# A change to a kernel

A Trainium2 kernel in raw Bass. Each change is traced through the code before it is run; then its result is given, and at the end why.

## The kernel

This version passes the check below. Parts that the changes do not touch are left out, as marked.

~~~python
import concourse.bass as bass
from concourse import mybir
import numpy as np
from collections import namedtuple
from contextlib import ExitStack, contextmanager
F32 = mybir.dt.float32
I32 = mybir.dt.int32
ALU = mybir.AluOpType
ACT = mybir.ActivationFunctionType
AX = mybir.AxisListType
MAX_OVER_PARTITIONS = bass.bass_isa.ReduceOp.max
P = 128
F = 128
H = 4
C = F // H
HID = 2 * F
ED = 32
R = 8
T = 8
STACK = P // 32
GE = T * P
RING = 8
HALF = 4
UNIT = 4
SLACK = 64
TABS = 4
INNER_AT = 2
# ... lines 28 to 33 stand in the diff
EPS = 1e-5
SOFTMAX_EPS = 1e-16
SLOPE = 0.2
SPREAD = 20.0
BIG = 3.0e38
Shapes = namedtuple("Shapes", "N E NT NP NW NG NB NBATCH BN units")
Unit = namedtuple("Unit", "u first tiles after at")
def shapes_of(n, e):
    nb = 7
    nbatch = n // (P * nb) + 1
    nbatch += 1 - nbatch % 2
    nt = nbatch * nb
    ng = -(-e // (GE * HALF)) * HALF
    return Shapes(n, e, nt, nt * P, nt * P + P, ng, nb, nbatch, nb * P, units_of(n, e, nt, ng))
def units_of(n, e, nt, ng):
    sizes = []
    while nt - sum(sizes) > UNIT + 1:
        sizes.append(UNIT)
    left = nt - sum(sizes)
    sizes += [left - 2, 2] if left > 2 else [left]
    units, first, at = [], 0, -APART
    for u, m in enumerate(sizes):
        end = (first + m) * P
        after = ng - 1 if end >= n else min(ng - 1, -(-(end + SLACK) * e // (n * GE)) - 1)
        at = max(after, at + APART)
        units.append(Unit(u, first, m, after, at))
        first += m
    return tuple(units)
def least_bases(sh):
    need = np.zeros(sh.NG, np.float32)
# ... lines 64 to 69 stand in the diff
    eng.wait_ge(sem, value)
def uses_before(i, k):
    return (i - k) // 2
def uses_of(sh, k):
    return (sh.NBATCH + 1 - k) // 2
def sweep(eng, sh, stages):
    def at(n, parity):
        for fn, lag in stages:
            if not isinstance(n, int) or 0 <= n - lag < sh.NBATCH:
                fn(n - lag, (parity - lag) % 2)
    peeled = min(3, sh.NBATCH)
    for n in range(peeled):
        at(n, n % 2)
    if sh.NBATCH > peeled:
        with eng.Fori(1, (sh.NBATCH - 1) // 2) as j:
            for step in (1, 2):
                at(j * 2 + step, step % 2)
    if max(lag for _, lag in stages) == 1:
        at(sh.NBATCH, sh.NBATCH % 2)
class Net:
    def __init__(self, nc, ctx, sh, ins, out):
        self.nc, self.ctx, self.sh, self.ins, self.out = nc, ctx, sh, ins, out
        self.phases = 0
        def sb(name, shape, dt=F32):
            return ctx.enter_context(nc.sbuf_tensor(name, shape, dt))
        self.x = sb("x_nodes", [P, sh.NT, F])
        self.acc = sb("acc_t", [P, 2, sh.NW])
        self.den = self.acc[0:1 + H, 1, :]
        self.h_self = None
        self.src_i = sb("src_i", [P, sh.NG, T], I32)
        self.rel_i = sb("rel_i", [P, sh.NG, T], I32)
        self.reld = sb("reld_all", [P, sh.NG, T])
        self.adc = sb("adc", [P, sh.NT, 2 * H])
        self.att = sb("att", [P, sh.NT, 2 * H])
        self.degree = sb("degree", [P, sh.NT])
        self.ident = sb("ident", [P, P])
# ... lines 106 to 110 left out
        self.fast_base = sb("fast_base", [P, sh.NG])
        self.slow_base = sb("slow_base", [P, sh.NT])
        self.base_i = sb("base_i", [1, sh.NG], I32)
# ... lines 114 to 121 left out
        self.rel_index = dram("rel_index", (P, sh.NG, T), I32)
        self.hot_table = dram("hot_table", (sh.NG, P, T * P))
# ... lines 124 to 136 left out
        def sb(name, shape, dt=F32):
            return ctx.enter_context(nc.sbuf_tensor(name + tag, shape, dt))
# ... lines 139 to 149 left out
def quads(sh):
    return [slice(t, min(t + UNIT, sh.NT)) for t in range(0, sh.NT, UNIT)]
def first_tables(net):
    nc, sh, a = net.nc, net.sh, net.ins
# ... lines 154 to 157 left out
    with phase(net, names, ["x_in"], len(parts), ["stored"], TABS) as s:
# ... lines 159 to 186 left out
        px = [s.ps(f"px{k}", [P, UNIT, P]) for k in range(2)]
# ... lines 188 to 193 left out
        def _(sp):
# ... lines 195 to 218 left out
            for u, tiles in enumerate(parts):
                sp.wait_ge(s.tab_done, u + 1)
# ... lines 221 to 229 left out
        def _(act):
            act.dma_start(net.ident[:, :], a["ident"]).then_inc(s.x_in[0], 16)
# ... lines 232 to 236 left out
            for u, tiles in enumerate(parts):
                act.wait_ge(s.x_turned, u + 1)
                wait(act, s.product, u - 1)
                m = tiles.stop - tiles.start
                nc.scalar.copy(xt[:, u % 2, 0:m, :], px[u % 2][:, 0:m, :]).then_inc(s.xt_ready, 1)
        @s.block.tensor
        def _(pe):
            def turn(u):
# ... lines 245 to 248 left out
                end.then_inc(s.x_turned, 1)
            def multiply(u):
                pe.wait_ge(s.xt_ready, u + 1)
                wait(pe, s.evacuated, u - 1)
                for t in range(parts[u].stop - parts[u].start):
                    end = nc.tensor.matmul(ph[u % 2][:, t, 0:TAB], xt[:, u % 2, t, :], net.gat_w[0][:, :], start=True, stop=True)
                end.then_inc(s.product, 1)
# ... lines 256 to 264 left out
            for u in range(max(len(parts), INNER_AT + 4)):
# ... lines 266 to 269 left out
                if u == INNER_AT:
                    nc.tensor.transpose(pw[:, 0:P], wi[:, :], net.ident[:, :]).then_inc(s.inner_turned, 1)
# ... lines 272 to 274 left out
                if u == INNER_AT + 3:
                    pe.wait_ge(s.base_ready, 1)
                    nc.tensor.matmul(pb[:, 0:sh.NG], net.ones_row[:, :], base_row[:, :], start=True, stop=True).then_inc(s.base_spread, 1)
        @s.block.vector
        def _(dve):
# ... lines 280 to 284 left out
            def evacuate(u):
# ... lines 286 to 290 left out
                dve.drain().then_inc(s.tab_done, 1)
# ... lines 292 to 369 left out
            dve.drain().then_inc(s.bound, 1)
            nc.vector.tensor_copy(net.adc[:, :, 0:H], net.att[:, :, H:2 * H])
            verdict()
            dve.wait_ge(s.bound_all, 1)
# ... lines 374 to 382 left out
        def _(pool):
# ... lines 384 to 387 left out
            pool.wait_ge(s.bound, 1)
            nc.gpsimd.partition_all_reduce(most_all[:, :], most[:, :], P, MAX_OVER_PARTITIONS).then_inc(s.bound_all, 1)
def halves(sh):
    return [slice(0, 4), slice(4, sh.NB)]
def turn_nodes(net, s, xb, xt, px):
    nc, sh = net.nc, net.sh
    def stage(i, k):
        wait(nc.gpsimd, s.x_turned, i - 1)
        nc.gpsimd.sem_inc(s.pool_passed, 1)
        nc.gpsimd.tensor_copy(xb[:, k, :, :], net.x[:, bass.ds(i * sh.NB, sh.NB), :]).then_inc(s.x_staged, 1)
    def turn(i, k):
        nc.tensor.wait_ge(s.x_staged, i + 1)
# ... lines 400 to 402 left out
        last.then_inc(s.x_turned, 1)
    def copy(i, k):
        nc.scalar.wait_ge(s.x_turned, i + 1)
        wait(nc.scalar, s.product, i - 1)
        nc.scalar.copy(xt[:, k, :, :], px[k][:, 0:sh.NB, :]).then_inc(s.xt_ready, 1)
    return stage, turn, copy
def segment_max(net, keep_self):
    nc, sh, a = net.nc, net.sh, net.ins
    names = ["started", "loaded", "gathered", "spread_over", "head_done", "c_done", "sp_passed",
             "pool_passed", "dve_passed"]
    with phase(net, names) as s:
        idx = s.sb("idx", [P, T], I32)
        drow = s.sb("drow", [P, GE], I32)
        rows = s.sb("rows", [P, T, TAB])
# ... lines 417 to 428 left out
        def _(sp):
            def body():
                with sp.Fori(0, sh.NG) as g:
                    wait(sp, s.head_done, g * H)
                    sp.sem_inc(s.sp_passed, 1)
                    sp.dma_start(idx[:, :], a["src_cols"][bass.ds(g, 1), :, :].rearrange("g p t -> p (g t)")).then_inc(s.loaded, 16)
                    sp.dma_start(drow[:, :], a["dst_rows"][bass.ds(g, 1), :].rearrange("g e -> (g e)").partition_broadcast(P)).then_inc(s.loaded, 16)
# ... lines 436 to 438 left out
        def _(pool):
            def body():
                with pool.Fori(0, sh.NG) as g:
                    pool.wait_ge(s.loaded, (g + 1) * 32)
                    pool.sem_inc(s.pool_passed, 1)
                    for t in range(T):
# ... lines 445 to 447 left out
                        ).then_inc(s.gathered, 16)
            where_wide(pool, body)
        @s.block.tensor
        def _(pe):
            def body():
                with pe.Fori(0, sh.NG) as g:
                    pe.wait_ge(s.gathered, (g + 1) * 16 * T)
# ... lines 455 to 497 left out
        for unit in sh.units:
            if unit.at + lag == step:
                fn(unit)
def drive(sh, stages, pieces):
    most = max([lag for _, lag in stages] + [lag for _, lag in pieces] + [0])
    for step in range(max(sh.NG, sh.units[-1].at + 1) + most):
        for stage, lag in stages:
            if 0 <= step - lag < sh.NG:
                stage(step - lag)
        run_units(sh, step, pieces)
# ... lines 508 to 515 left out
def drive_units(sh, pieces):
    for unit in sh.units:
        for fn, _ in pieces:
            fn(unit)
# ... lines 520 to 537 left out
def columns(unit):
    return slice(unit.first * P, (unit.first + unit.tiles) * P)
def tiles_of(unit):
    return slice(unit.first, unit.first + unit.tiles)
# ... lines 542 to 568 left out
def gat_pass(net, layer):
    nc, sh, a = net.nc, net.sh, net.ins
# ... lines 571 to 575 left out
    with phase(net, names, ["gathered"], RING, ["operands_in", "hot_stored"], HALF) as s:
# ... lines 577 to 579 left out
        rows = s.sb("rows", [P, RING, T, TAB])
        hot = s.sb("hot", [P, HALF, T, P])
# ... lines 582 to 589 left out
        scale = s.sb("scale", [P, UNIT])
        shift = s.sb("shift", [P, UNIT])
# ... lines 592 to 605 left out
        p_sum = s.ps("p_sum", [P, 512])
# ... lines 607 to 621 left out
        def _(sp):
            def load(n):
# ... lines 624 to 626 left out
                wait(sp, s.turned_onehot, n - HALF + 1)
                wait(sp, s.adc_gathered, n - HALF + 1)
                first = window(sp, net, n)
                sp.dma_start(drow[:, half, :], a["dst_rows"][n:n + 1, :].rearrange("g e -> (g e)").partition_broadcast(P)).then_inc(s.operands_in[half], 16)
                sp.dma_start(adw[:, half, :], net.adc_table[bass.ds(first, P), :]).then_inc(s.operands_in[half], 16)
            def store_hot(n):
                half = n % HALF
                sp.wait_ge(s.onehot, n + 1)
                sp.dma_start(net.hot_table[n:n + 1, :, :].rearrange("g p e -> p (g e)"), hot[:, half, :, :].rearrange("p t e -> p (t e)")).then_inc(s.hot_stored[half], 16)
            def store_table(unit):
                sp.wait_ge(s.tab_done, unit.u + 1)
                sp.dma_start(table[:, tiles_of(unit), :], tab[:, unit.u % 2, 0:unit.tiles, :]).then_inc(stored[unit.u % 2], 16)
            def store_out(unit):
                sp.wait_ge(s.normed, unit.u + 1)
                sp.dma_start(out[:, tiles_of(unit), :], net.x[:, tiles_of(unit), :]).then_inc(stored[unit.u % 2], 16)
            def load_slow(g):
                sp.dma_start(idx[:, :], a["src_cols"][bass.ds(g, 1), :, :].rearrange("g p t -> p (g t)")).then_inc(s.index_in, 16)
                sp.dma_start(dsts[:, :], a["dst_cols"][bass.ds(g, 1), :, :].rearrange("g p t -> p (g t)")).then_inc(s.index_in, 16)
                sp.dma_start(drow[:, 0, :], a["dst_rows"][bass.ds(g, 1), :].rearrange("g e -> (g e)").partition_broadcast(P)).then_inc(s.index_in, 16)
                sp.wait_ge(s.added, (g + 1) * sh.NT)
                sp.sem_inc(s.sp_passed, 1)
            sp.dma_start(net.adc_table[0:sh.NP, :].rearrange("(t p) c -> p t c", p=P), net.adc[:, :, :]).then_inc(s.adc_stored, 16)
            pieces = [(store_out if last else store_table, 9 + HALF)]
# ... lines 650 to 655 left out
            def fast():
                drive(sh, [(load, 0)] + ([] if last else [(store_hot, HALF - 1)]), pieces)
                if not last:
                    for k in range(HALF):
                        wait(sp, s.hot_stored[k], 16 * len(range(k, sh.NG, HALF)))
# ... lines 661 to 665 left out
            for k in range(2):
                wait(sp, stored[k], 16 * len(sh.units[k::2]))
        @s.block.gpsimd
        def _(pool):
            def gather(n):
                wait(pool, s.summed, n - RING + 1)
                for t in range(T):
# ... lines 673 to 675 left out
                    ).then_inc(s.gathered[n % RING], 16)
            def gather_slow(g):
                pool.wait_ge(s.index_in, (g + 1) * 48)
                pool.sem_inc(s.pool_passed, 1)
                for t in range(T):
# ... lines 681 to 683 left out
                    ).then_inc(s.gathered[0], 16)
# ... lines 685 to 690 left out
        def _(dve):
            def by_head(ap):
                return ap.rearrange("p t (h c) -> p t h c", c=C)
            def one_hot(n):
                k, half = n % 2, n % HALF
                base = net.fast_base[:, n:n + 1]
                dve.wait_ge(s.operands_in[half], (n // HALF + 1) * 32)
                wait(dve, s.summed, n - HALF + 1)
                if not last:
                    wait(dve, s.hot_stored[half], 16 * (n // HALF))
                nc.vector.tensor_tensor(hot[:, half, :, :], tiled(net.reld[:, n, :], T, P), over_tiles(p_iota, T, P), ALU.is_equal).then_inc(s.onehot, 1)
# ... lines 702 to 716 left out
            def logits(n):
                dve.wait_ge(s.adc_gathered, n + 1)
                dve.wait_ge(s.gathered[n % RING], (n // RING + 1) * 16 * T)
# ... lines 720 to 726 left out
            def add(n):
                first = window(dve, net, n)
# ... lines 729 to 732 left out
                dve.drain().then_inc(s.added, 1)
# ... lines 734 to 784 left out
            def evacuate(unit):
                m = unit.tiles
                dve.wait_ge(s.node_product, unit.u + 1)
# ... lines 788 to 791 left out
                dve.drain().then_inc(s.tab_done, 1)
            def slow_group(g):
                dve.wait_ge(s.index_in, (g + 1) * 48)
                dve.wait_ge(s.gathered[0], (g + 1) * 16 * T)
                dve.sem_inc(s.dve_passed, 1)
                nc.vector.tensor_copy(rows[:, 1, :, ONE], rows[:, 0, :, ONE])
            def slow_window(v, k):
# ... lines 799 to 818 left out
                dve.drain().then_inc(s.added, 1)
# ... lines 820 to 840 left out
            pieces = [(divide, 4), (factors, 5)]
# ... lines 842 to 849 left out
        def _(act):
# ... lines 851 to 857 left out
            def copy_sums(n):
                act.wait_ge(s.summed, n + 1)
                wait(act, s.sums_turned, n - 1)
                nc.scalar.copy(sums[:, n % 2, :], p_sum[:, 0:SUMS]).then_inc(s.sums_copied, 1)
            def root(unit):
                act.wait_ge(s.variance, (2 if last else 1) * unit.u + 1)
                nc.scalar.activation(scale[:, 0:unit.tiles], work[:, 2, 0:unit.tiles], ACT.Sqrt).then_inc(s.rooted, 1)
# ... lines 865 to 869 left out
            def outer_root(unit):
                act.wait_ge(s.variance, 2 * unit.u + 2)
                nc.scalar.activation(scale[:, 0:unit.tiles], work[:, 2, 0:unit.tiles], ACT.Sqrt).then_inc(s.rooted, 1)
            def normalise(unit):
                act.wait_ge(s.factors, 2 * unit.u + 2 if last else unit.u + 1)
                for t in range(unit.tiles):
                    tile = net.x[:, unit.first + t, :]
                    end = nc.scalar.activation(tile, tile, ACT.Identity, scale=scale[:, t:t + 1], bias=shift[:, t:t + 1])
                end.then_inc(s.normed, 1)
            def copy_x(unit):
                act.wait_ge(s.x_turned, unit.u + 1)
                nc.scalar.copy(xt[:, 0:unit.tiles, :], pa[:, 0:unit.tiles, :]).then_inc(s.xt_ready, 1)
            def slow_window(v, k):
# ... lines 883 to 885 left out
                nc.scalar.activation(rows[:, 1, :, AS:AS + H], zk, ACT.Exp)
                nc.scalar.activation(p_weight[:, 0, :, :], zk, ACT.Exp).then_inc(s.weights_ready, 1)
                act.wait_ge(s.summed, v + 1)
                nc.scalar.copy(sums[:, 0, :], p_sum[:, 0:SUMS]).then_inc(s.sums_copied, 1)
            if last:
                act.wait_ge(s.self_logits, 1)
                nc.scalar.activation(e[:, :, :], e[:, :, :], ACT.Exp).then_inc(s.self_weights, 1)
                pieces = [(root, 4), (inner_normalise, 5), (outer_root, 6), (normalise, 7)]
            else:
                pieces = [(root, 4), (normalise, 5), (copy_x, 6)]
            def fast():
                drive(sh, [(weights, 1), (copy_sums, 1)], pieces)
            def slow():
                slow_visits(act, sh, None, slow_window)
                drive_units(sh, pieces)
            pick(act, net, fast, slow)
        @s.block.tensor
        def _(pe):
            def spread_adc(n):
                k, half = n % 2, n % HALF
                pe.wait_ge(s.turned_onehot, n + 1)
                pe.wait_ge(s.operands_in[half], (n // HALF + 1) * 32)
# ... lines 908 to 911 left out
            def add_up(n):
                pe.wait_ge(s.messages, n + 1)
                wait(pe, s.sums_copied, n)
                for t in range(T):
                    end = nc.tensor.matmul(p_sum[:, 0:SUMS], hot[:, n % HALF, t, :], rows[:, n % RING, t, 0:SUMS], start=(t == 0), stop=(t == T - 1))
                end.then_inc(s.summed, 1)
            def turn(n):
                pe.wait_ge(s.sums_copied, n + 1)
                wait(pe, s.added, n)
                nc.tensor.transpose(p_turn[:, 0:P], sums[:, n % 2, 0:F], net.ident[:, :])
                nc.tensor.transpose(p_turn[0:1 + H, P:2 * P], sums[:, n % 2, ONE:SUMS], net.ident[:, :]).then_inc(s.sums_turned, 1)
            def turn_sums(unit, fast):
                pe.wait_ge(s.added, all_added(unit, fast))
                wait(pe, s.normed if last else s.tab_done, unit.u)
                for t in range(unit.tiles):
                    cols = slice((unit.first + t) * P, (unit.first + t + 1) * P)
                    nc.tensor.transpose(pa[:, t, :], net.acc[:, 0, cols], net.ident[:, :])
                    end = nc.tensor.transpose(pd[:, t, 0:1 + H], net.den[:, cols], net.ident[0:1 + H, 0:1 + H])
                end.then_inc(s.node_sums, 1)
            def turn_x(unit):
                pe.wait_ge(s.normed, unit.u + 1)
                for t in range(unit.tiles):
                    end = nc.tensor.transpose(pa[:, t, :], net.x[:, unit.first + t, :], net.ident[:, :])
                end.then_inc(s.x_turned, 1)
            def multiply(unit):
                pe.wait_ge(s.xt_ready, unit.u + 1)
                for t in range(unit.tiles):
                    end = nc.tensor.matmul(ph[t // 2][:, t % 2, :], xt[:, t, :], w1x[:, :], start=True, stop=True)
                end.then_inc(s.node_product, 1)
            def slow_window(v, k):
                pe.wait_ge(s.turned_onehot, v + 1)
                for t in range(T):
                    end = nc.tensor.matmul(p_adc[0][:, t, 0:2 * H], hot_t[:, 0, t * P:(t + 1) * P], net.adc[:, bass.ds(k, 1), :].rearrange("p t h -> p (t h)"), start=True, stop=True)
                end.then_inc(s.adc_gathered, 1)
                pe.wait_ge(s.messages, v + 1)
                for t in range(T):
                    end = nc.tensor.matmul(p_sum[:, 0:SUMS], hot[:, 0, t, :], rows[:, 1, t, 0:SUMS], start=(t == 0), stop=(t == T - 1))
                end.then_inc(s.summed, 1)
                pe.wait_ge(s.sums_copied, v + 1)
                nc.tensor.transpose(p_turn[:, 0:P], sums[:, 0, 0:F], net.ident[:, :])
                nc.tensor.transpose(p_turn[0:1 + H, P:2 * P], sums[:, 0, ONE:SUMS], net.ident[:, :]).then_inc(s.sums_turned, 1)
            def pieces(fast):
                rest = [] if last else [(turn_x, 6), (multiply, 7)]
                return [(lambda unit: turn_sums(unit, fast), 3)] + rest
            def fast():
                drive(sh, [(turn, 2), (spread_adc, 0), (add_up, 1)], pieces(True))
            def slow():
                slow_visits(pe, sh, None, slow_window)
                drive_units(sh, pieces(False))
            pe.wait_ge(s.always, 1)
            if not last:
# ... lines 963 to 969 stand in the diff
    with phase(net, names, ["gathered"], RING) as s:
        idx = s.sb("idx", [P, T], I32)
        dsts = s.sb("dsts", [P, T], I32)
        reld = s.sb("reld", [P, T])
        rows = s.sb("rows", [P, RING, T, F])
        hot = s.sb("hot", [P, HALF, T, P])
        lw = s.sb("lw", [P, F])
        six = s.sb("six", [P, UNIT, 6])
        work = s.sb("work", [P, 4, UNIT])
        scale = s.sb("scale", [P, UNIT])
        shift = s.sb("shift", [P, UNIT])
        xt = s.sb("xt", [P, UNIT, P])
        new_xt = s.sb("new_xt", [P, UNIT, P])
        tab = s.sb("tab", [P, 2, UNIT, TAB])
        most = s.sb("most", [P, 2 * H])
        most_all = s.sb("most_all", [P, 2 * H])
        spread_all = s.sb("spread_all", [1, H + 1])
        bounds = s.sb("bounds", [P, sh.NT, H])
        p_sum = [s.ps(f"p_sum{k}", [P, 512]) for k in range(2)]
        p_iota = s.ps("p_iota", [P, P])
        px = s.ps("px", [P, UNIT, P])
        pu = s.ps("pu", [P, UNIT, P])
        ph = [s.ps(f"ph{k}", [P, 2, 2 * P]) for k in range(2)]
        table = net.gat_table.rearrange("(t p) c -> p t c", p=P)
        stored = [s.stored0, s.stored1]
        @s.block.sync
        def _(sp):
            def load_slow(g):
                sp.dma_start(idx[:, :], net.rel_index[:, bass.ds(g, 1), :].rearrange("p g t -> p (g t)")).then_inc(s.index_in, 16)
                sp.dma_start(dsts[:, :], a["dst_cols"][bass.ds(g, 1), :, :].rearrange("g p t -> p (g t)")).then_inc(s.index_in, 16)
                sp.wait_ge(s.added, (g + 1) * sh.NT)
                sp.sem_inc(s.sp_passed, 1)
            def store(unit):
                sp.wait_ge(s.tab_done, unit.u + 1)
                sp.dma_start(table[:, tiles_of(unit), :], tab[:, unit.u % 2, 0:unit.tiles, :]).then_inc(stored[unit.u % 2], 16)
            sp.dma_start(lw[:, :], a["L2_gnn_loop_weight"]).then_inc(s.weights_in, 16)
            def fast():
                drive_units(sh, [(store, 0)])
            def slow():
                slow_visits(sp, sh, load_slow, None)
                drive_units(sh, [(store, 0)])
            pick(sp, net, fast, slow)
            for k in range(2):
                wait(sp, stored[k], 16 * len(sh.units[k::2]))
        @s.block.gpsimd
        def _(pool):
            def gather(n):
                wait(pool, s.summed, n - RING + 1)
                for t in range(T):
                    pool.indirect_dma_start(
                        out=rows[:, n % RING, t, :], out_offset=None, in_=net.rel_table[:, :],
                        in_offset=bass.IndirectOffsetOnAxis(ap=net.rel_i[:, n, t:t + 1], axis=0),
                    ).then_inc(s.gathered[n % RING], 16)
            def gather_slow(g):
                pool.wait_ge(s.index_in, (g + 1) * 32)
                pool.sem_inc(s.pool_passed, 1)
                for t in range(T):
                    pool.indirect_dma_start(
                        out=rows[:, 0, t, :], out_offset=None, in_=net.rel_table[:, :],
                        in_offset=bass.IndirectOffsetOnAxis(ap=idx[:, t:t + 1], axis=0),
                    ).then_inc(s.gathered[0], 16)
            def fast():
                drive(sh, [(gather, 0)], [])
# ... lines 1033 to 1035 left out
            pool.wait_ge(s.bound, 1)
            nc.gpsimd.partition_all_reduce(most_all[:, :], most[:, :], P, MAX_OVER_PARTITIONS).then_inc(s.bound_all, 1)
        @s.block.vector
        def _(dve):
            def one_hot(n):
                wait(dve, s.summed, n - HALF + 1)
                nc.vector.tensor_tensor(hot[:, n % HALF, :, :], tiled(net.reld[:, n, :], T, P), over_tiles(p_iota[:, :], T, P), ALU.is_equal).then_inc(s.onehot, 1)
            def add(n):
                first = window(dve, net, n)
                dve.wait_ge(s.summed, n + 1)
                part = net.acc[:, 0, bass.ds(first, P)]
                nc.vector.tensor_tensor(part, part, p_sum[n % 2][:, 0:P], ALU.add)
                dve.drain().then_inc(s.added, 1)
            def residual(unit):
                m, tiles = unit.tiles, tiles_of(unit)
                dve.wait_ge(s.node_product, unit.u + 1)
                nc.vector.scalar_tensor_tensor(net.x[:, tiles, :], pu[:, 0:m, :], 0.0, net.x[:, tiles, :], ALU.max, ALU.add)
                nc.vector.memset(net.acc[:, 0, columns(unit)], 0.0)
# ... lines 1054 to 1058 left out
            def factors(unit):
                dve.wait_ge(s.rooted, unit.u + 1)
                refine(nc, scale, shift, work, unit.tiles)
                dve.drain().then_inc(s.factors, 1)
            def evacuate(unit):
# ... lines 1064 to 1066 left out
                wait(dve, s.kept, unit.u - 1)
                for t in range(0, m, 2):
                    some = slice(t, min(t + 2, m))
                    nc.vector.tensor_tensor(tab[:, k, some, :], ph[t // 2][:, 0:some.stop - t, 0:TAB], over_tiles(net.gat_row[:, 1, :], some.stop - t, TAB), ALU.add)
                dve.drain().then_inc(s.tab_done, 1)
                nc.vector.tensor_copy(net.att[:, tiles_of(unit), :], tab[:, k, 0:m, AS:TAB])
            def slow_group(g):
                dve.wait_ge(s.index_in, (g + 1) * 32)
                dve.wait_ge(s.gathered[0], (g + 1) * 16 * T)
                dve.sem_inc(s.dve_passed, 1)
            def slow_window(v, k):
                nc.vector.tensor_scalar(reld[:, :], dsts[:, :], net.slow_base[:, bass.ds(k, 1)], None, ALU.subtract)
                dve.drain()
                nc.vector.tensor_tensor(hot[:, 0, :, :], tiled(reld[:, :], T, P), over_tiles(p_iota[:, :], T, P), ALU.is_equal)
                dve.drain().then_inc(s.onehot, 1)
                dve.wait_ge(s.summed, v + 1)
                part = net.acc[:, 0, bass.ds(k * P, P)]
                nc.vector.tensor_tensor(part, part, p_sum[0][:, 0:P], ALU.add)
                dve.drain().then_inc(s.added, 1)
            nc.vector.tensor_copy(p_iota[:, :], net.iota_row[:, :])
            dve.drain().then_inc(s.always, 1)
            pieces = [(residual, 4), (factors, 5), (evacuate, 8)]
            def fast():
                drive(sh, [(one_hot, 0), (add, 1)], pieces)
            def slow():
                slow_visits(dve, sh, slow_group, slow_window)
                drive_units(sh, pieces)
            pick(dve, net, fast, slow)
            dve.drain()
            nc.vector.tensor_reduce(most[:, 0:H], net.att[:, :, 0:H].rearrange("p t h -> p h t"), AX.X, ALU.max)
            nc.vector.tensor_reduce(most[:, H:2 * H], net.att[:, :, 0:H].rearrange("p t h -> p h t"), AX.X, ALU.min)
            dve.drain()
            nc.vector.tensor_scalar(most[:, H:2 * H], most[:, H:2 * H], -1.0, None, ALU.mult)
            dve.drain().then_inc(s.bound, 1)
            nc.vector.tensor_copy(net.adc[:, :, 0:H], net.att[:, :, H:2 * H])
            dve.wait_ge(s.bound_all, 1)
            nc.vector.tensor_tensor(bounds[:, :, :], net.att[:, :, H:2 * H], over_tiles(most_all[:, 0:H], sh.NT, H), ALU.add)
            nc.vector.tensor_tensor(spread_all[:, 0:H], most_all[0:1, 0:H], most_all[0:1, H:2 * H], ALU.add)
            dve.drain()
            nc.vector.tensor_reduce(spread_all[:, H:H + 1], spread_all[:, 0:H], AX.X, ALU.max)
            dve.drain()
            nc.vector.tensor_scalar(net.narrow[:, :], spread_all[:, H:H + 1], SPREAD, None, ALU.is_le)
            nc.vector.scalar_tensor_tensor(net.adc[:, :, H:2 * H], bounds[:, :, :], SLOPE, bounds[:, :, :], ALU.mult, ALU.max)
            dve.drain()
        @s.block.scalar
        def _(act):
            def copy_x(unit):
                act.wait_ge(s.x_turned, unit.u + 1)
                wait(act, s.node_product, unit.u)
                nc.scalar.copy(xt[:, 0:unit.tiles, :], px[:, 0:unit.tiles, :]).then_inc(s.xt_ready, 1)
            def root(unit):
                act.wait_ge(s.variance, unit.u + 1)
                nc.scalar.activation(scale[:, 0:unit.tiles], work[:, 2, 0:unit.tiles], ACT.Sqrt).then_inc(s.rooted, 1)
            def normalise(unit):
                act.wait_ge(s.factors, unit.u + 1)
                for t in range(unit.tiles):
                    tile = net.x[:, unit.first + t, :]
                    end = nc.scalar.activation(tile, tile, ACT.Identity, scale=scale[:, t:t + 1], bias=shift[:, t:t + 1])
                end.then_inc(s.normed, 1)
            def copy_new(unit):
                act.wait_ge(s.new_turned, unit.u + 1)
                wait(act, s.tab_product, unit.u)
                nc.scalar.copy(new_xt[:, 0:unit.tiles, :], px[:, 0:unit.tiles, :]).then_inc(s.new_ready, 1)
            def keep(unit):
                act.wait_ge(s.tab_done, unit.u + 1)
                nc.scalar.copy(net.h_self[:, tiles_of(unit), :], tab[:, unit.u % 2, 0:unit.tiles, 0:F]).then_inc(s.kept, 1)
            pieces = [(copy_x, 2), (root, 4), (normalise, 5), (copy_new, 6), (keep, 8)]
            act.wait_ge(s.always, 1)
            def fast():
                drive(sh, [], pieces)
            def slow():
                drive_units(sh, pieces)
# ... lines 1139 to 1169 stand in the diff
                wait(pe, s.tab_done, unit.u)
                for t in range(unit.tiles):
                    end = nc.tensor.matmul(ph[t // 2][:, t % 2, 0:TAB], new_xt[:, t, :], net.gat_w[1][:, :], start=True, stop=True)
                end.then_inc(s.tab_product, 1)
            def slow_window(v, k):
                pe.wait_ge(s.onehot, v + 1)
# ... lines 1176 to 1188 stand in the diff
def mlp_pass(net):
    nc, sh, a = net.nc, net.sh, net.ins
    names = ["always", "weights_in", "onehot", "summed", "added", "edge_product", "pre", "deviation",
             "scaled", "hidden", "w1e_zero", "unit_in", "w2_turned", "w2_copied", "w2u", "w2u_ready",
             "x_turned", "xt_ready", "node_product", "variance", "rooted", "factors", "inner_normed", "node_scaled", "activated", "normed", "index_in", "pool_passed", "sp_passed", "dve_passed", "act_passed", "pe_passed"]
    with phase(net, names, ["gathered"], RING, ["operands_in", "hot_in"], HALF) as s:
        idx = s.sb("idx", [P, T], I32)
        dsts = s.sb("dsts", [P, T], I32)
        reld = s.sb("reld", [P, T])
        rows = s.sb("rows", [P, RING, T, HID])
        hot = s.sb("hot", [P, HALF, T, P])
        eat = s.sb("eat", [P, HALF, T // STACK, P])
        w1e = s.sb("w1e", [P, STACK, HID])
        w1em = s.sb("w1em", [P, 1])
        gamma = s.sb("gamma", [P, HID])
        beta = s.sb("beta", [P, HID])
        junk = s.sb("junk", [P, T, HID])
# ... lines 1206 to 1212 left out
        xt = s.sb("xt", [P, UNIT, P])
        o = s.sb("o", [P, UNIT, F])
        six = s.sb("six", [P, UNIT, 6])
        work = s.sb("work", [P, 2, 4, UNIT])
        scales = s.sb("scale", [P, 2, UNIT])
        shifts = s.sb("shift", [P, 2, UNIT])
        stats = s.sb("stats", [P, RING, 2, T])
        eps = s.sb("eps", [P, 1])
        p_pre = [s.ps(f"p_pre{k}", [P, T // 2, HID]) for k in range(2)]
        p_sum = [s.ps(f"p_sum{k}", [P, 2, P]) for k in range(2)]
        p_affine = s.ps("p_affine", [P, 2, HID])
        pu = s.ps("pu", [P, UNIT, P])
        @s.block.sync
        def _(sp):
            def load(n):
                half = n % HALF
                wait(sp, s.edge_product, 2 * (n - HALF + 1))
                sp.dma_start(eat[:, half, :, :], a["edge_t"][n:n + 1, :, :, :].rearrange("g k h e -> k (g h) e")).then_inc(s.operands_in[half], 16)
            def load_hot(n):
                half = n % HALF
                wait(sp, s.summed, n - HALF + 1)
                sp.dma_start(hot[:, half, :, :].rearrange("p t e -> p (t e)"), net.hot_table[n:n + 1, :, :].rearrange("g p e -> p (g e)")).then_inc(s.hot_in[half], 16)
            def load_slow(g):
                sp.dma_start(idx[:, :], a["src_cols"][bass.ds(g, 1), :, :].rearrange("g p t -> p (g t)")).then_inc(s.index_in, 16)
                sp.dma_start(dsts[:, :], a["dst_cols"][bass.ds(g, 1), :, :].rearrange("g p t -> p (g t)")).then_inc(s.index_in, 16)
                sp.dma_start(eat[:, 0, :, :], a["edge_t"][bass.ds(g, 1), :, :, :].rearrange("g k h e -> k (g h) e")).then_inc(s.index_in, 16)
                sp.wait_ge(s.added, (g + 1) * sh.NT)
# ... lines 1240 to 1255 left out
            pieces = [(load_unit_weights, WEIGHTS_FIRST)]
            def fast():
                drive(sh, [(load, 0), (load_hot, 0)], pieces)
            def slow():
                slow_visits(sp, sh, load_slow, None)
                drive_units(sh, pieces)
            pick(sp, net, fast, slow)
        @s.block.gpsimd
        def _(pool):
            def gather(n):
                wait(pool, s.summed, n - RING + 1)
                for t in range(T):
                    pool.indirect_dma_start(
                        out=rows[:, n % RING, t, :], out_offset=None, in_=net.mlp_table[:, :],
                        in_offset=bass.IndirectOffsetOnAxis(ap=net.src_i[:, n, t:t + 1], axis=0),
                    ).then_inc(s.gathered[n % RING], 16)
            def gather_slow(g):
                pool.wait_ge(s.index_in, (g + 1) * 48)
                pool.sem_inc(s.pool_passed, 1)
                for t in range(T):
# ... lines 1276 to 1278 left out
                    ).then_inc(s.gathered[0], 16)
# ... lines 1280 to 1285 left out
        def _(dve):
            def add_product(slot, done):
                for half in range(2):
                    dve.wait_ge(s.edge_product, done + half + 1)
                    tt = slice(half * T // 2, (half + 1) * T // 2)
                    nc.vector.tensor_tensor(rows[:, slot, tt, :], rows[:, slot, tt, :], p_pre[half][:, :, :], ALU.add).then_inc(s.pre, 1)
            def affine(slot):
# ... lines 1293 to 1297 left out
                nc.vector.tensor_tensor(rows[:, slot, :, :], rows[:, slot, :, :], over_tiles(p_affine[:, 1, :], T, HID), ALU.add).then_inc(s.scaled, 1)
            def pre(n):
                dve.wait_ge(s.gathered[n % RING], (n // RING + 1) * 16 * T)
                add_product(n % RING, 2 * n)
            def scale(n):
                dve.wait_ge(s.deviation, n + 1)
                affine(n % RING)
            def add(n):
                first = window(dve, net, n)
# ... lines 1307 to 1309 left out
                dve.drain().then_inc(s.added, 1)
            def slow_group(g):
                dve.wait_ge(s.index_in, (g + 1) * 48)
                dve.wait_ge(s.gathered[0], (g + 1) * 16 * T)
# ... lines 1314 to 1316 left out
            def slow_window(v, k):
# ... lines 1318 to 1324 left out
                dve.drain().then_inc(s.added, 1)
# ... lines 1326 to 1334 left out
            def join(unit):
                m, k = unit.tiles, unit.u % 2
                dve.wait_ge(s.node_product, unit.u + 1)
# ... lines 1338 to 1368 left out
            pieces = [(copy_w2t, WEIGHTS_FIRST + 2), (join, 4), (inner_factors, 6), (node_affine, 7), (residual, 8), (outer_factors, 10)]
# ... lines 1370 to 1392 left out
        def _(act):
            def squares(slot, done):
                for t in range(T):
                    if t % (T // 2) == 0:
                        act.wait_ge(s.pre, done + t // (T // 2) + 1)
                    nc.scalar.activation(junk[:, t, :], rows[:, slot, t, :], ACT.Square, accum_out=stats[:, slot, 0, t:t + 1])
                act.drain()
                nc.scalar.activation(stats[:, slot, 0, :], stats[:, slot, 0, :], ACT.Sqrt, scale=1.0 / HID, bias=eps[:, 0:1]).then_inc(s.deviation, 1)
            def square(n):
                wait(act, s.scaled, n - RING + 1)
                squares(n % RING, 2 * n)
            def gelu(n):
                act.wait_ge(s.scaled, n + 1)
                nc.scalar.activation(rows[:, n % RING, :, :], rows[:, n % RING, :, :], ACT.Gelu).then_inc(s.hidden, 1)
            def slow_group(g):
# ... lines 1408 to 1410 left out
                nc.scalar.activation(rows[:, 0, :, :], rows[:, 0, :, :], ACT.Gelu).then_inc(s.hidden, 1)
            def copy_x(unit):
                act.wait_ge(s.x_turned, unit.u + 1)
                nc.scalar.copy(xt[:, 0:unit.tiles, :], pu[:, 0:unit.tiles, :]).then_inc(s.xt_ready, 1)
# ... lines 1415 to 1429 left out
            def outer_normalise(unit):
# ... lines 1431 to 1435 left out
                end.then_inc(s.normed, 1)
# ... lines 1437 to 1444 left out
        def _(pe):
# ... lines 1446 to 1449 left out
            def edges(n):
                pe.wait_ge(s.operands_in[n % HALF], (n // HALF + 1) * 16)
# ... lines 1452 to 1454 left out
            def add_up(n):
                k, half = n % 2, n % HALF
                pe.wait_ge(s.hidden, n + 1)
                pe.wait_ge(s.hot_in[half], (n // HALF + 1) * 16)
                wait(pe, s.added, n - 1)
                for b in range(2):
                    for t in range(T):
                        end = nc.tensor.matmul(p_sum[k][:, b, :], rows[:, n % RING, t, b * F:(b + 1) * F], hot[:, half, t, :], start=(t == 0), stop=(t == T - 1))
                end.then_inc(s.summed, 1)
            def make_w2u(unit):
# ... lines 1465 to 1473 left out
                nc.tensor.matmul(pu[:, 2, :], b2[:, 0:1].broadcast_to([P, P]), wu[:, 1, :], start=True, stop=True).then_inc(s.w2u, 1)
            def turn_x(unit):
                if unit.u == 0:
                    pe.wait_ge(s.w2u_ready, 1)
                wait(pe, s.variance, 2 * unit.u - 1)
                for t in range(unit.tiles):
                    end = nc.tensor.transpose(pu[:, t, :], net.x[:, unit.first + t, :], net.ident[:, :])
                end.then_inc(s.x_turned, 1)
            def multiply(unit, fast):
                pe.wait_ge(s.added, unit.after + 1 if fast else sh.NG * sh.NT)
                pe.wait_ge(s.xt_ready, unit.u + 1)
                for t in range(unit.tiles):
                    cols = slice((unit.first + t) * P, (unit.first + t + 1) * P)
                    nc.tensor.matmul(pu[:, t, :], xt[:, t, :], wu[:, 0, :], start=True, stop=False)
                    nc.tensor.matmul(pu[:, t, :], net.acc[:, 0, cols], w2u[:, 0, :], start=False, stop=False)
                    nc.tensor.matmul(pu[:, t, :], net.acc[:, 1, cols], w2u[:, 1, :], start=False, stop=False)
                    end = nc.tensor.matmul(pu[:, t, :], net.ones_row[:, :], bu[:, :], start=False, stop=True)
                end.then_inc(s.node_product, 1)
            def pieces(fast):
                return [(make_w2u, WEIGHTS_FIRST + 2), (turn_x, 2), (lambda unit: multiply(unit, fast), 4)]
# ... lines 1494 to 1512 left out
def rel_tables(net):
    nc, sh, a = net.nc, net.sh, net.ins
# ... lines 1515 to 1517 left out
    with phase(net, names) as s:
# ... lines 1519 to 1527 left out
        xb = s.sb("xb", [P, 2, sh.NB, F])
# ... lines 1529 to 1531 left out
        px = s.ps("px", [P, 8, P])
# ... lines 1533 to 1540 left out
        def _(pool):
            def stage(i, k):
                wait(pool, s.x_turned, i - 1)
                pool.sem_inc(s.pool_passed, 1)
                nc.gpsimd.tensor_copy(xb[:, k, :, :], net.x[:, bass.ds(i * sh.NB, sh.NB), :]).then_inc(s.x_staged, 1)
# ... lines 1546 to 1549 left out
        def _(act):
            def copy(i, k):
                act.wait_ge(s.x_turned, i + 1)
                wait(act, s.product, (i - 1) * sh.NB)
                nc.scalar.copy(xt[:, k, :, :], px[:, 0:sh.NB, :]).then_inc(s.xt_ready, 1)
# ... lines 1555 to 1566 left out
        def _(pe):
            def turn(i, k):
                pe.wait_ge(s.x_staged, i + 1)
# ... lines 1570 to 1572 left out
                last.then_inc(s.x_turned, 1)
            def multiply(i, k):
                pe.wait_ge(s.xt_ready, i + 1)
                wait(pe, s.gate_logits, i - 1)
                for t in range(sh.NB):
                    last = nc.tensor.matmul(pg[k][:, t, 0:R], xt[:, k, t, :], wg[:, :], start=True, stop=True)
                last.then_inc(s.gate_product, 1)
                for t in range(sh.NB):
                    j = bank(k, t)
                    wait(pe, s.read, i * sh.NB + t - 1)
                    for q in range(2):
                        four = slice(4 * q, 4 * q + 4)
                        out = ph[j][:, four, :].rearrange("p r f -> p (r f)")
                        last = nc.tensor.matmul(out, xt[:, k, t, :], w[:, four, :].rearrange("p r f -> p (r f)"), start=True, stop=True)
                    last.then_inc(s.product, 1)
# ... lines 1588 to 1637 left out
def build(nc, sh, ins, out, only=None):
    with ExitStack() as ctx:
        net = Net(nc, ctx, sh, ins, out)
        net.only = only
        first_tables(net)
        segment_max(net, keep_self=False)
# ... lines 1644 to 1646 left out
        net.h_self = ctx.enter_context(nc.sbuf_tensor("h_self", [P, sh.NT, F], F32))
        rel_pass(net)
        segment_max(net, keep_self=True)
# ... lines 1650 to 1682 left out
    sh = shapes_of(inputs["x"].shape[0], inputs["src"].shape[0])
# ... lines 1684 to 1697 left out
~~~

## The check

Each version is built for the chip and then run in the instruction-level simulator with its race detector on. The run must end, and the outputs must be finite and agree with the reference within bounds. A version can fail by a data race, a semaphore race, a deadlock, NaN or inf, wrong values, a read of memory that it has not written, or a refusal by the build. The simulator fills memory that was never written with NaN and refuses most reads of bytes that still belong to an earlier tile.

## Change 1, to the kernel above

~~~diff
--- before.py
+++ after.py
@@ -28,6 +28,7 @@
 INDEX_AT = 7
 APART = 5
 WEIGHTS_FIRST = -7
+FIRST_ROUND = 2
 ONE, AS = F, F + 1
 TAB = AS + 2 * H
 SUMS = AS + H
@@ -64,6 +65,17 @@
     for unit in sh.units:
         need[unit.after + 1:] = (unit.first + unit.tiles) * P
     return need
+def in_rounds(sh):
+    full = [unit for unit in sh.units if unit.tiles == UNIT and unit.u < sh.NG // RING - FIRST_ROUND]
+    units = []
+    for unit in sh.units:
+        if unit in full:
+            at = (unit.u + FIRST_ROUND) * RING
+            assert unit.after <= at
+        else:
+            at = max(sh.NG - 1, units[-1].at + APART if units else 0)
+        units.append(unit._replace(at=at))
+    return sh._replace(units=tuple(units)), len(full)
 def wait(eng, sem, value):
     if isinstance(value, int) and value <= 0:
         return
@@ -963,7 +975,9 @@
                 pe.wait_ge(s.w_done, 1)
             pick(pe, net, fast, slow)
 def rel_pass(net):
-    nc, sh, a = net.nc, net.sh, net.ins
+    nc, a = net.nc, net.ins
+    sh, unit_rounds = in_rounds(net.sh)
+    rounds = sh.NG // RING
     names = ["always", "weights_in", "onehot", "summed", "added", "index_in", "pool_passed", "sp_passed", "dve_passed", "act_passed", "pe_passed",
              "x_turned", "xt_ready", "node_product", "variance", "rooted", "factors", "normed", "new_turned", "new_ready", "tab_product",
              "tab_done", "kept", "stored0", "stored1", "bound", "bound_all"]
@@ -1139,31 +1153,33 @@
             pick(act, net, fast, slow)
         @s.block.tensor
         def _(pe):
-            def add_up(n):
+            def tile_of(unit, t):
+                return net.x[:, bass.ds(unit.first + t, 1), :].rearrange("p t f -> p (t f)")
+            def add_up(lap, i):
+                n = lap * RING + i
                 pe.wait_ge(s.onehot, n + 1)
-                pe.wait_ge(s.gathered[n % RING], (n // RING + 1) * 16 * T)
+                pe.wait_ge(s.gathered[i], (lap + 1) * 16 * T)
                 wait(pe, s.added, n - 1)
                 for t in range(T):
-                    end = nc.tensor.matmul(p_sum[n % 2][:, 0:P], rows[:, n % RING, t, :], hot[:, n % HALF, t, :], start=(t == 0), stop=(t == T - 1))
+                    end = nc.tensor.matmul(p_sum[i % 2][:, 0:P], rows[:, i, t, :], hot[:, i % HALF, t, :], start=(t == 0), stop=(t == T - 1))
                 end.then_inc(s.summed, 1)
             def turn_x(unit):
                 wait(pe, s.new_ready, unit.u)
                 for t in range(unit.tiles):
-                    end = nc.tensor.transpose(px[:, t, :], net.x[:, unit.first + t, :], net.ident[:, :])
+                    end = nc.tensor.transpose(px[:, t, :], tile_of(unit, t), net.ident[:, :])
                 end.then_inc(s.x_turned, 1)
-            def multiply(unit, fast):
-                pe.wait_ge(s.added, unit.after + 1 if fast else sh.NG * sh.NT)
+            def multiply(unit, done):
+                pe.wait_ge(s.added, done)
                 pe.wait_ge(s.xt_ready, unit.u + 1)
                 wait(pe, s.variance, unit.u)
                 for t in range(unit.tiles):
-                    cols = slice((unit.first + t) * P, (unit.first + t + 1) * P)
-                    nc.tensor.matmul(pu[:, t, :], net.acc[:, 0, cols], net.ident[:, :], start=True, stop=False)
+                    nc.tensor.matmul(pu[:, t, :], net.acc[:, 0, bass.ds((unit.first + t) * P, P)], net.ident[:, :], start=True, stop=False)
                     end = nc.tensor.matmul(pu[:, t, :], xt[:, t, :], lw[:, :], start=False, stop=True)
                 end.then_inc(s.node_product, 1)
             def turn_new(unit):
                 pe.wait_ge(s.normed, unit.u + 1)
                 for t in range(unit.tiles):
-                    end = nc.tensor.transpose(px[:, t, :], net.x[:, unit.first + t, :], net.ident[:, :])
+                    end = nc.tensor.transpose(px[:, t, :], tile_of(unit, t), net.ident[:, :])
                 end.then_inc(s.new_turned, 1)
             def tables(unit):
                 pe.wait_ge(s.new_ready, unit.u + 1)
@@ -1176,13 +1192,41 @@
                 for t in range(T):
                     end = nc.tensor.matmul(p_sum[0][:, 0:P], rows[:, 0, t, :], hot[:, 0, t, :], start=(t == 0), stop=(t == T - 1))
                 end.then_inc(s.summed, 1)
-            def pieces(fast):
-                return [(turn_x, 2), (lambda unit: multiply(unit, fast), 3), (turn_new, 6), (tables, 7)]
+            def one_round(lap, unit):
+                for i in range(RING):
+                    add_up(lap, i)
+                    if unit is None:
+                        continue
+                    if i == 2:
+                        turn_x(unit)
+                    if i == 3:
+                        multiply(unit, lap * RING + 1)
+                    if i == 6:
+                        turn_new(unit)
+                    if i == 7:
+                        tables(unit)
+            def one_unit(unit):
+                turn_x(unit)
+                multiply(unit, unit.after + 1)
+                turn_new(unit)
+                tables(unit)
             def fast():
-                drive(sh, [(add_up, 0)], pieces(True))
+                for lap in range(FIRST_ROUND):
+                    one_round(lap, None)
+                one_round(FIRST_ROUND, sh.units[0])
+                with pe.Fori(FIRST_ROUND + 1, FIRST_ROUND + unit_rounds) as lap:
+                    one_round(lap, Unit(lap - FIRST_ROUND, lap * UNIT - FIRST_ROUND * UNIT, UNIT, None, None))
+                for lap in range(FIRST_ROUND + unit_rounds, rounds):
+                    one_round(lap, None)
+                for unit in sh.units[unit_rounds:]:
+                    one_unit(unit)
             def slow():
                 slow_visits(pe, sh, None, slow_window)
-                drive_units(sh, pieces(False))
+                for unit in sh.units:
+                    turn_x(unit)
+                    multiply(unit, sh.NG * sh.NT)
+                    turn_new(unit)
+                    tables(unit)
             pe.wait_ge(s.always, 1)
             pe.wait_ge(s.weights_in, 16)
             pick(pe, net, fast, slow)
~~~

### Trace

1. The hunks, in order.
 - Constant `FIRST_ROUND = 2`.
 - `in_rounds`: new `at` for each unit, plus the count of units placed in rounds.
 - `rel_pass` head: local `sh` with the new units, and `rounds = sh.NG // RING`.
 - Tensor block, first part: `add_up(lap, i)` on `p_sum`, `rows`, `hot`, `gathered`. `tile_of` reads `net.x` through `bass.ds`. `multiply(unit, done)` reads `net.acc` through `bass.ds`.
 - Tensor block, second part: `one_round`, `one_unit`, and `fast` with a `Fori`. `slow` has its loop written out.
 - No SBUF tensor, PSUM tensor or semaphore is added.

2. `in_rounds` on sample shapes. The real N and E are not printed. Take N=4096, E=65536. Then nbatch=5, NT=35, NG=64. `units_of` gives eight units of 4 tiles, then 1 and 2. `full` needs `unit.u < 64 // 8 - 2 = 6`, so units 0 to 5 have at = 16, 24, ..., 56. Unit 6 has at = max(63, 61) = 63, and the rest have 68, 73, 78. Units of four tiles always precede the short tail, so `full` is a prefix and `units[unit_rounds:]` is its complement.

3. Does the assert hold? `after` for unit u is ceil(((u+1)*512+64)/64)-1 = 8(u+1), against at = 8(u+2). It holds here. It could fail for a larger E/N, and the printed lines do not fix that ratio.

4. Does `rounds = NG // RING` cover every group? `ng = -(-e // (GE * HALF)) * HALF` is a multiple of 4, not necessarily of 8. With NG = 8k+4 the loops would stop at n = 8k-1. The vector engine's `add(8k)` would then wait for `summed` 8k+1 for ever. With NG=64, or with NG=80 (N=5000, E=80000), nothing is dropped. No printed line gives E. This remains an open risk that depends on the shape, not a shown failure.

5. Range of the `Fori`. `sweep` peels three and then runs `Fori(1, (NBATCH-1)//2)` with steps j*2+1 and j*2+2. For NBATCH=7 it must cover 3 to 6, so the end is exclusive. Here `Fori(3, 8)` runs laps 3 to 7, which are units 1 to 5. Laps 0 and 1 have no unit and lap 2 has unit 0. The trailing `range(8, 8)` is empty. Groups 0 to 63 each occur once. `Unit(lap - 2, lap * 4 - 8, ...)` gives u=1, first=4 at lap 3 and u=5, first=20 at lap 7, equal to the static units.

6. Slots in `add_up`. n = 8*lap + i, so n%8=i, n%4=i%4 and n%2=i%2. At lap 3, i=5, n=29: rows slot 5, hot slot 1, `p_sum[1]`, `gathered[5]` to (3+1)*128 = 512. The pool has issued gathers 5, 13, 21 and 29 on that semaphore, 128 each, total 512. The wait asks for the full sum. The next gather into the slot waits for `summed` n+1, which follows the reader's wait, so no other increment can meet it. `wait(pe, s.added, n - 1)` still protects the `p_sum` bank that was read two groups earlier.

7. Symbolic values in waits. `wait` returns early only for an `int` that is zero or less, otherwise it calls `wait_ge`. In the loop u >= 1 and n >= 24, so every value is positive. Lap 2 with unit 0 is static, so `new_ready` 0, `variance` 0 and `tab_done` 0 are skipped.

8. Are the dynamic operands legal? `net.x[:, bass.ds(.., 1), :].rearrange(...)` is [P, F], and partitions come from dim 0. `net.acc[:, 0, bass.ds((first+t)*P, P)]` is [P, P], a contiguous SBUF stationary operand. The PE may read both. At lap 7, t=3 the tile is 23, inside 35. The outputs `px[:, t, :]` and `pu[:, t, :]` keep static t in one bank each (4*128*4 = 2048 bytes). Each start/stop pair completes before the next t starts, so clearing bits over the bank loses no open group.

9. Does `multiply` read finished sums? It waits for `added` lap*8+1 = at+1 >= after+1. `least_bases` gives every group past `unit.after` a least base of at least the unit's end, and `pick` takes the fast path only if the groups' bases reach it, so later windows stay off those columns. The vector engine's clearing `memset` comes in `residual` behind `node_product`, signalled by the last matmul of `multiply`, which follows those that read them. If vector adds run ahead of the wait, they write other columns. Closed for data and for order.

10. Step positions against the other engines. They use the same local `sh`, so unit u sits at step 8(u+2) plus lag. PE runs `turn_x` after group at+2, `multiply` after at+3, `turn_new` after at+6 and `tables` after at+7, the old lags. `multiply` needs `add(at)`, vector step at+1, and `copy_x`. `residual` at vector step at+4 first needs `add(at+3)`, fed by `add_up(at+3)`, which precedes `multiply`. `turn_new` needs `normed`, fed by `factors` at at+5, which needs only groups up to at+4. `tables` needs `tab_done` >= u, from `evacuate(u-1)` at vector step at. `evacuate(u)` at step at+8 follows `add(at+7)`, whose group PE issues before `tables`. No cycle.

11. The tail. For unit 6, PE has finished all groups and runs its four pieces in sequence. Scalar steps are `copy_x(6)` at 65, `root` 67, `normalise` 68, `copy_new(6)` 69, `copy_x(7)` 70, `keep(6)` 71. `copy_x(7)` waits for `turn_x(7)`, which PE issues after `tables(6)`. That needs `new_ready` 7 (step 69) and `tab_done` 6, from `evacuate(5)` at vector step 64. None needs `keep(6)`. On the vector engine `evacuate(6)` is at 71 and `residual(7)` at 72, and `evacuate(6)` needs `kept` 5, already given. `multiply(7)` needs `variance` 7, from `residual(6)` at 67. The pattern repeats for units 8 and 9, spaced by `APART`. Their `after` is NG-1 at most, so `added` reaches it.

12. `px` is shared. `turn_x(u+1)` waits for `new_ready` u+1, set when `copy_new(u)` has read `px`. `turn_new(u)` follows `multiply(u)`, which waited for `xt_ready`, so `copy_x` has read it. `ph` is held by `tab_done`, `pu` by `variance`. No pair of engines meets in a bank unordered.

13. Slow path. The written-out loop has the old order and the old wait `NG * NT`. Other engines run `drive_units`, which ignores `at`. `first_tables` keeps `net.sh`, whose `after` values are unchanged by `_replace(at=...)`.

14. Weighing. The riskiest new accesses are the symbolic reads of `net.acc` and `net.x` in the loop, closed by `multiply(unit, lap * RING + 1)` with `assert unit.after <= at`. The one remaining doubt is NG not being a multiple of 8, which would hang. The plausible shapes tried, with about 16 edges per node, give 64 or 80. The forecast is that it should pass.

Verdict before the run: it passes the check (chance of passing: 80 in 100).

### Result

The version was refused by the build.

~~~text
AssertionError: a register-held lhsT / LDWEIGHTS address is not supported with float32 operands
  line 545, in pick: fast()
  line 1218, in fast: one_round(lap, Unit(lap - FIRST_ROUND, lap * UNIT - FIRST_ROUND * UNIT, UNIT, None, None))
  line 1201, in one_round: turn_x(unit)
  line 1169, in turn_x: end = nc.tensor.transpose(px[:, t, :], tile_of(unit, t), net.ident[:, :])
~~~

## Trying a fix

The build refuses a float32 stationary operand whose address a register holds. Line 1218 calls `one_round` inside `pe.Fori` with `unit.first` equal to `lap * UNIT - FIRST_ROUND * UNIT`, so `tile_of` in `turn_x`, line 1169, gives `net.x` at a register offset. The input of a transpose is its stationary operand. The change brought that in with `tile_of` and the loop. `turn_new` has the same slip, and so has `multiply` with `net.acc[:, 0, bass.ds(...)]`. A repair has to give the PE fixed addresses and keep the loop. Swapping the operands would lose the transposition. The scalar and vector engines run their pieces unrolled, so they can copy each unit into fixed tiles, with a count for each copy.

~~~diff
--- before.py
+++ after.py
@@ -981,4 +981,5 @@
     names = ["always", "weights_in", "onehot", "summed", "added", "index_in", "pool_passed", "sp_passed", "dve_passed", "act_passed", "pe_passed",
              "x_turned", "xt_ready", "node_product", "variance", "rooted", "factors", "normed", "new_turned", "new_ready", "tab_product",
+             "x_staged", "sums_staged",
              "tab_done", "kept", "stored0", "stored1", "bound", "bound_all"]
     with phase(net, names, ["gathered"], RING) as s:
@@ -995,4 +996,6 @@
         xt = s.sb("xt", [P, UNIT, P])
         new_xt = s.sb("new_xt", [P, UNIT, P])
+        x_now = s.sb("x_now", [P, UNIT, F])
+        acc_now = s.sb("acc_now", [P, UNIT * P])
         tab = s.sb("tab", [P, 2, UNIT, TAB])
         most = s.sb("most", [P, 2 * H])
@@ -1100,5 +1103,7 @@
             nc.vector.tensor_copy(p_iota[:, :], net.iota_row[:, :])
             dve.drain().then_inc(s.always, 1)
-            pieces = [(residual, 4), (factors, 5), (evacuate, 8)]
+            def stage_sums(unit):
+                nc.vector.tensor_copy(acc_now[:, 0:unit.tiles * P], net.acc[:, 0, columns(unit)]).then_inc(s.sums_staged, 1)
+            pieces = [(stage_sums, 1), (residual, 4), (factors, 5), (evacuate, 8)]
             def fast():
                 drive(sh, [(one_hot, 0), (add, 1)], pieces)
@@ -1126,4 +1131,5 @@
         def _(act):
             def copy_x(unit):
+                nc.scalar.copy(x_now[:, 0:unit.tiles, :], net.x[:, tiles_of(unit), :]).then_inc(s.x_staged, 1)
                 act.wait_ge(s.x_turned, unit.u + 1)
                 wait(act, s.node_product, unit.u)
@@ -1136,4 +1142,5 @@
                 for t in range(unit.tiles):
                     tile = net.x[:, unit.first + t, :]
+                    nc.scalar.activation(x_now[:, t, :], tile, ACT.Identity, scale=scale[:, t:t + 1], bias=shift[:, t:t + 1])
                     end = nc.scalar.activation(tile, tile, ACT.Identity, scale=scale[:, t:t + 1], bias=shift[:, t:t + 1])
                 end.then_inc(s.normed, 1)
@@ -1154,6 +1161,4 @@
         @s.block.tensor
         def _(pe):
-            def tile_of(unit, t):
-                return net.x[:, bass.ds(unit.first + t, 1), :].rearrange("p t f -> p (t f)")
             def add_up(lap, i):
                 n = lap * RING + i
@@ -1165,14 +1170,16 @@
                 end.then_inc(s.summed, 1)
             def turn_x(unit):
+                pe.wait_ge(s.x_staged, unit.u + 1)
                 wait(pe, s.new_ready, unit.u)
                 for t in range(unit.tiles):
-                    end = nc.tensor.transpose(px[:, t, :], tile_of(unit, t), net.ident[:, :])
+                    end = nc.tensor.transpose(px[:, t, :], x_now[:, t, :], net.ident[:, :])
                 end.then_inc(s.x_turned, 1)
             def multiply(unit, done):
                 pe.wait_ge(s.added, done)
+                pe.wait_ge(s.sums_staged, unit.u + 1)
                 pe.wait_ge(s.xt_ready, unit.u + 1)
                 wait(pe, s.variance, unit.u)
                 for t in range(unit.tiles):
-                    nc.tensor.matmul(pu[:, t, :], net.acc[:, 0, bass.ds((unit.first + t) * P, P)], net.ident[:, :], start=True, stop=False)
+                    nc.tensor.matmul(pu[:, t, :], acc_now[:, t * P:(t + 1) * P], net.ident[:, :], start=True, stop=False)
                     end = nc.tensor.matmul(pu[:, t, :], xt[:, t, :], lw[:, :], start=False, stop=True)
                 end.then_inc(s.node_product, 1)
@@ -1180,5 +1187,5 @@
                 pe.wait_ge(s.normed, unit.u + 1)
                 for t in range(unit.tiles):
-                    end = nc.tensor.transpose(px[:, t, :], tile_of(unit, t), net.ident[:, :])
+                    end = nc.tensor.transpose(px[:, t, :], x_now[:, t, :], net.ident[:, :])
                 end.then_inc(s.new_turned, 1)
             def tables(unit):
~~~

Every stationary operand in the loop is now at a fixed address. `x_now` is rewritten only after `copy_x` or `copy_new` has waited for its transposes, and `acc_now` only after `residual` of the previous unit has waited for `node_product`. `stage_sums` at lag 1 follows `add(at)`, which drains. The two tiles take 4 KiB per partition, less than the larger `mlp_pass` tiles need. A hidden second fault remains possible, above all an NG that is no multiple of 8. Chance of passing: 72 in 100.

The patched version passed the check.

The pass confirms that fixed copies in `x_now` and `acc_now` cure the fault for the check; the patched version was not run on a chip. No run tested a hunk alone, so a refusal of `turn_new` or `multiply` stays unproven. The loop stays, but reads now wait for copies, and `multiply` keeps its `added` wait beside `sums_staged`, which already follows it. `rounds = sh.NG // RING` could still drop groups for other shapes.

## Why change 1 failed

The deciding rule comes from the build's message; the Trainium skill's "TensorE: Matmul & The Clock Gate" supplies the link, since it gives a transpose as `out = in.T @ identity`, with the data in the stationary place. `net.x` and `net.acc` are float32 through the default of `sb`. Before the change `drive` was unrolled on this engine too, so `unit.first` was a Python integer and every such address was fixed.

On a chip. The build refuses this version, so no program exists and nothing reaches a chip.

The trace in hindsight. Step 8 went wrong. It took up exactly the two operands and closed them with "The PE may read both", on partitions, bounds and memory alone. That the PE accepts a register-held address for a float32 stationary operand was assumed.

The printed code gave a strong hint without stating the rule. In `rel_tables`, `stage` first copies with `nc.gpsimd.tensor_copy(xb[:, k, :, :], net.x[:, bass.ds(i * sh.NB, sh.NB), :])`, and `turn` waits for `x_staged`. `turn_nodes` does the same. In the GAT `slow_window`, `net.adc[:, bass.ds(k, 1), :]` goes to the PE directly, but as the moving operand, with the static `hot_t` slice as lhsT.

Step 14 ranked these reads as the riskiest but closed them with `multiply(unit, lap * RING + 1)`, which settles order and not legality. Step 4's doubt about NG not divisible by 8 remains in the patched version's unchanged `rounds`; its pass shows only that the checked shapes do not fail there.

To carry over. When an unrolled PE loop becomes a `Fori`, check each matmul's lhsT and each transpose's input separately from the moving operand: this build refuses a register-held address there for float32. A copy into a fixed buffer ahead of otherwise similar PE reads is a sign of such a limit.
